# Start-up order of the first image load against the vector engine's zero fills

A Trainium2 kernel in raw Bass, reviewed for correctness before it was run.

## The reference

~~~python
import numpy as np
import jax
import jax.numpy as jnp
def _softmax(x, axis=-1):
    return jax.nn.softmax(x, axis=axis)
def _gelu(x):
    return jax.nn.gelu(x, approximate=True)
def _silu(x):
    return jax.nn.silu(x)
def _sigmoid(x):
    return jax.nn.sigmoid(x)
def _layernorm(x, axis=-1, eps=1e-05):
    m = jnp.mean(x, axis=axis, keepdims=True)
    v = jnp.var(x, axis=axis, keepdims=True)
    return (x - m) / jnp.sqrt(v + eps)
def _scatter_add(tgt, idx, src, axis=0):
    return tgt.at[idx].add(src)
def _segment_sum(src, seg, n):
    return jax.ops.segment_sum(src, seg, n)
kernel_name = 'mk_metaformer_d2_conv_nhwc256_r4_5b2418'
def setup_inputs(seed: int=0):
    np.random.seed(seed)
    _w = jnp.asarray
    def _rec_inputs():
        import jax
        import jax.numpy as jnp
        _gk = jax.random.key(seed)
        x = -0.0002023 + 1 * jax.random.normal(jax.random.fold_in(_gk, 1), (8, 56, 56, 64), jnp.float32)
        return x
    x = _rec_inputs()
    def _L0_conv_setup():
        import jax, jax.numpy as jnp
        import numpy as np
        GAMMA = 2.0
        EPS = 1e-12
        key = jax.random.key(seed)
        k1, k2 = jax.random.split(key)
        B, H, W_, C = (8, 56, 56, 64)
        x = jax.random.normal(k1, (B, H, W_, C), dtype=jnp.float32)
        W = jax.random.normal(k2, (C, C), dtype=jnp.float32) * 0.05
        return {'x': x, 'W': W}
    _L0_conv_all = _L0_conv_setup()
    _L0_conv_in = {k: v for k, v in _L0_conv_all.items() if k in ('W',)}
    del _L0_conv_all
    def _L0_ffn_setup():
        import jax, jax.numpy as jnp
        import numpy as np
        D_MODEL = 64
        N_EXPERTS = 16
        HIDDEN = 128
        SCALE = 0.02
        key = jax.random.key(seed)
        ks = jax.random.split(key, 5)
        x = jax.random.normal(ks[0], (4, 2048, D_MODEL), dtype=jnp.float32)
        gate_w = jax.random.normal(ks[1], (D_MODEL, N_EXPERTS), dtype=jnp.float32) * SCALE
        gate_b = jnp.zeros((N_EXPERTS,), dtype=jnp.float32)
        w1 = jax.random.normal(ks[2], (N_EXPERTS, D_MODEL, HIDDEN), dtype=jnp.float32) * SCALE
        w2 = jax.random.normal(ks[3], (N_EXPERTS, D_MODEL, HIDDEN), dtype=jnp.float32) * SCALE
        w3 = jax.random.normal(ks[4], (N_EXPERTS, HIDDEN, D_MODEL), dtype=jnp.float32) * SCALE
        return {'x': x, 'gate_w': gate_w, 'gate_b': gate_b, 'w1': w1, 'w2': w2, 'w3': w3}
    _L0_ffn_all = _L0_ffn_setup()
    _L0_ffn_in = {k: v for k, v in _L0_ffn_all.items() if k in ('gate_w', 'gate_b', 'w1', 'w2', 'w3')}
    del _L0_ffn_all
    def _L1_conv_setup():
        import jax, jax.numpy as jnp
        import numpy as np
        from jax import lax
        K_SIZE = 3
        STRIDE = 1
        PADDING = 1
        def _dcnv2(x, offset_w, offset_b, dcn_weight):
            k, stride, padding = (K_SIZE, STRIDE, PADDING)
            N, H, W, C = x.shape
            kk = k * k
            om = lax.conv_general_dilated(x, offset_w, window_strides=(stride, stride), padding='SAME', dimension_numbers=('NHWC', 'HWIO', 'NHWC')) + offset_b
            offset = om[..., :2 * kk]
            mask = jax.nn.sigmoid(om[..., 2 * kk:])
            oH = (H + 2 * padding - (k - 1)) // stride
            oW = (W + 2 * padding - (k - 1)) // stride
            pad_x = jnp.pad(x, ((0, 0), (padding, padding + 1), (padding, padding + 1), (0, 0)))
            base_y = jnp.arange(oH, dtype=x.dtype) * stride + padding
            base_x = jnp.arange(oW, dtype=x.dtype) * stride + padding
            kr = jnp.arange(k, dtype=x.dtype) - (k - 1) / 2.0
            inner_y = jnp.repeat(kr, k)
            inner_x = jnp.tile(kr, k)
            off_yx = offset.reshape(N, oH, oW, kk, 2)
            pos_y = base_y[None, :, None, None] + inner_y[None, None, None, :] + off_yx[..., 0]
            pos_x = base_x[None, None, :, None] + inner_x[None, None, None, :] + off_yx[..., 1]
            pos_y = jnp.clip(pos_y, 0.0, H + 2 * padding - 1.0)
            pos_x = jnp.clip(pos_x, 0.0, W + 2 * padding - 1.0)
            y1 = jnp.floor(pos_y)
            x1 = jnp.floor(pos_x)
            y1i = y1.astype(jnp.int32)
            x1i = x1.astype(jnp.int32)
            y2i = y1i + 1
            x2i = x1i + 1
            gather = jax.vmap(lambda px, yi, xi: px[yi, xi])
            v1 = gather(pad_x, y1i, x1i)
            v2 = gather(pad_x, y1i, x2i)
            v3 = gather(pad_x, y2i, x1i)
            v4 = gather(pad_x, y2i, x2i)
            lh = (pos_y - y1)[..., None]
            lw = (pos_x - x1)[..., None]
            hh = 1.0 - lh
            hw = 1.0 - lw
            value = (hh * hw * v1 + hh * lw * v2 + lh * hw * v3 + lh * lw * v4) * mask[..., None]
            value = jnp.transpose(value, (0, 1, 2, 4, 3)).reshape(N, oH, oW, C * kk)
            w = jnp.transpose(dcn_weight, (1, 2, 3, 0)).reshape(C * kk, -1)
            return jnp.einsum('nhwc,cf->nhwf', value, w)
        key = jax.random.key(seed)
        k1, k2, k3 = jax.random.split(key, 3)
        x = jax.random.normal(k1, (4, 16, 16, 64), dtype=jnp.float32)
        offset_w = jax.random.normal(k2, (3, 3, 64, 27), dtype=jnp.float32) * 0.01
        offset_b = jnp.zeros((1, 1, 1, 27), dtype=jnp.float32)
        dcn_weight = jax.random.normal(k3, (64, 64, 3, 3), dtype=jnp.float32) * 0.02
        return {'x': x, 'offset_w': offset_w, 'offset_b': offset_b, 'dcn_weight': dcn_weight}
    _L1_conv_all = _L1_conv_setup()
    _L1_conv_in = {k: v for k, v in _L1_conv_all.items() if k in ('offset_w', 'offset_b', 'dcn_weight')}
    del _L1_conv_all
    def _L1_ffn_setup():
        import jax, jax.numpy as jnp
        import numpy as np
        B, S, D = (8, 1024, 64)
        H = 4 * D
        CAPACITY = 0.5
        key = jax.random.key(seed)
        ks = jax.random.split(key, 6)
        x = jax.random.normal(ks[0], (B, S, D), dtype=jnp.float32)
        attention_mask = jnp.zeros((B, 1, 1, S), dtype=jnp.float32)
        wr = jax.random.normal(ks[1], (D, 1), dtype=jnp.float32) * 0.02
        br = jnp.zeros((1,), dtype=jnp.float32)
        w1 = jax.random.normal(ks[2], (D, H), dtype=jnp.float32) * 0.02
        b1 = jnp.zeros((H,), dtype=jnp.float32)
        w2 = jax.random.normal(ks[3], (H, D), dtype=jnp.float32) * 0.02
        b2 = jnp.zeros((D,), dtype=jnp.float32)
        return {'x': x, 'attention_mask': attention_mask, 'wr': wr, 'br': br, 'w1': w1, 'b1': b1, 'w2': w2, 'b2': b2}
    _L1_ffn_all = _L1_ffn_setup()
    _L1_ffn_in = {k: v for k, v in _L1_ffn_all.items() if k in ('attention_mask', 'wr', 'br', 'w1', 'b1', 'w2', 'b2')}
    del _L1_ffn_all
    return {'x': x, 'L0_conv_W': _L0_conv_in['W'], 'L0_ffn_gate_w': _L0_ffn_in['gate_w'], 'L0_ffn_gate_b': _L0_ffn_in['gate_b'], 'L0_ffn_w1': _L0_ffn_in['w1'], 'L0_ffn_w2': _L0_ffn_in['w2'], 'L0_ffn_w3': _L0_ffn_in['w3'], 'L1_conv_offset_w': _L1_conv_in['offset_w'], 'L1_conv_offset_b': _L1_conv_in['offset_b'], 'L1_conv_dcn_weight': _L1_conv_in['dcn_weight'], 'L1_ffn_attention_mask': _L1_ffn_in['attention_mask'], 'L1_ffn_wr': _L1_ffn_in['wr'], 'L1_ffn_br': _L1_ffn_in['br'], 'L1_ffn_w1': _L1_ffn_in['w1'], 'L1_ffn_b1': _L1_ffn_in['b1'], 'L1_ffn_w2': _L1_ffn_in['w2'], 'L1_ffn_b2': _L1_ffn_in['b2']}
def reference(x, L0_conv_W, L0_ffn_gate_w, L0_ffn_gate_b, L0_ffn_w1, L0_ffn_w2, L0_ffn_w3, L1_conv_offset_w, L1_conv_offset_b, L1_conv_dcn_weight, L1_ffn_attention_mask, L1_ffn_wr, L1_ffn_br, L1_ffn_w1, L1_ffn_b1, L1_ffn_w2, L1_ffn_b2):
    import jax
    import jax.numpy as jnp
    def _L0_conv_ref(x, W):
        import jax, jax.numpy as jnp
        import numpy as np
        GAMMA = 2.0
        EPS = 1e-12
        B, H, Wd, C = x.shape
        hw = H * Wd
        t = jnp.einsum('bhwc,cd->bhwd', x, W).reshape(B, hw, C)
        xf = x.reshape(B, hw, C)
        inv_norm = jax.lax.rsqrt(jnp.maximum(jnp.sum(xf * xf, axis=-1, keepdims=True), EPS))
        xn = xf * inv_norm
        sim = jnp.einsum('bic,bjc->bij', xn, xn)
        sim = jnp.power(jax.nn.relu(sim), GAMMA)
        y = jnp.einsum('bij,bjc->bic', sim, t)
        return y.reshape(B, H, Wd, C)
    def _L0_ffn_ref(x, gate_w, gate_b, w1, w2, w3):
        import jax, jax.numpy as jnp
        import numpy as np
        D_MODEL = 64
        N_EXPERTS = 16
        HIDDEN = 128
        SCALE = 0.02
        n_experts = w1.shape[0]
        logits = jnp.einsum('bsd,de->bse', x, gate_w) + gate_b
        probs = jax.nn.softmax(logits, axis=-1)
        top_probs, top_idx = jax.lax.top_k(probs, 2)
        top_probs = top_probs / jnp.sum(top_probs, axis=-1, keepdims=True)
        dispatch = jnp.sum(jax.nn.one_hot(top_idx, n_experts, dtype=x.dtype) * top_probs[..., None], axis=-2)
        h1 = jnp.einsum('bsd,edh->bseh', x, w1)
        h2 = jnp.einsum('bsd,edh->bseh', x, w2)
        hidden = jax.nn.silu(h1) * h2
        expert_out = jnp.einsum('bseh,eho->bseo', hidden, w3)
        return jnp.einsum('bseo,bse->bso', expert_out, dispatch)
    def _L1_conv_ref(x, offset_w, offset_b, dcn_weight):
        import jax, jax.numpy as jnp
        import numpy as np
        from jax import lax
        K_SIZE = 3
        STRIDE = 1
        PADDING = 1
        def _dcnv2(x, offset_w, offset_b, dcn_weight):
            k, stride, padding = (K_SIZE, STRIDE, PADDING)
            N, H, W, C = x.shape
            kk = k * k
            om = lax.conv_general_dilated(x, offset_w, window_strides=(stride, stride), padding='SAME', dimension_numbers=('NHWC', 'HWIO', 'NHWC')) + offset_b
            offset = om[..., :2 * kk]
            mask = jax.nn.sigmoid(om[..., 2 * kk:])
            oH = (H + 2 * padding - (k - 1)) // stride
            oW = (W + 2 * padding - (k - 1)) // stride
            pad_x = jnp.pad(x, ((0, 0), (padding, padding + 1), (padding, padding + 1), (0, 0)))
            base_y = jnp.arange(oH, dtype=x.dtype) * stride + padding
            base_x = jnp.arange(oW, dtype=x.dtype) * stride + padding
            kr = jnp.arange(k, dtype=x.dtype) - (k - 1) / 2.0
            inner_y = jnp.repeat(kr, k)
            inner_x = jnp.tile(kr, k)
            off_yx = offset.reshape(N, oH, oW, kk, 2)
            pos_y = base_y[None, :, None, None] + inner_y[None, None, None, :] + off_yx[..., 0]
            pos_x = base_x[None, None, :, None] + inner_x[None, None, None, :] + off_yx[..., 1]
            pos_y = jnp.clip(pos_y, 0.0, H + 2 * padding - 1.0)
            pos_x = jnp.clip(pos_x, 0.0, W + 2 * padding - 1.0)
            y1 = jnp.floor(pos_y)
            x1 = jnp.floor(pos_x)
            y1i = y1.astype(jnp.int32)
            x1i = x1.astype(jnp.int32)
            y2i = y1i + 1
            x2i = x1i + 1
            gather = jax.vmap(lambda px, yi, xi: px[yi, xi])
            v1 = gather(pad_x, y1i, x1i)
            v2 = gather(pad_x, y1i, x2i)
            v3 = gather(pad_x, y2i, x1i)
            v4 = gather(pad_x, y2i, x2i)
            lh = (pos_y - y1)[..., None]
            lw = (pos_x - x1)[..., None]
            hh = 1.0 - lh
            hw = 1.0 - lw
            value = (hh * hw * v1 + hh * lw * v2 + lh * hw * v3 + lh * lw * v4) * mask[..., None]
            value = jnp.transpose(value, (0, 1, 2, 4, 3)).reshape(N, oH, oW, C * kk)
            w = jnp.transpose(dcn_weight, (1, 2, 3, 0)).reshape(C * kk, -1)
            return jnp.einsum('nhwc,cf->nhwf', value, w)
        return _dcnv2(x, offset_w, offset_b, dcn_weight)
    def _L1_ffn_ref(x, attention_mask, wr, br, w1, b1, w2, b2):
        import jax, jax.numpy as jnp
        import numpy as np
        B, S, D = (8, 1024, 64)
        H = 4 * D
        CAPACITY = 0.5
        b, s, d = x.shape
        weights = (jnp.einsum('bsd,do->bso', x, wr) + br)[..., 0]
        k = max(1, int(CAPACITY * s))
        kk = k - 1 if k > 1 else 1
        _, idx = jax.lax.top_k(weights, k)
        sel_idx = idx[:, :kk]
        sel = jnp.take_along_axis(x, sel_idx[:, :, None], axis=1)
        h = jax.nn.gelu(jnp.einsum('bkd,dh->bkh', sel, w1) + b1)
        y = jnp.einsum('bkh,hd->bkd', h, w2) + b2
        w_sel = jnp.take_along_axis(weights, sel_idx, axis=1)
        y = y * w_sel[..., None]
        batch_idx = jnp.arange(b)[:, None]
        processed = jnp.zeros_like(x).at[batch_idx, sel_idx].set(y)
        return processed + x
    def _gn(v, G=32, eps=1e-05):
        B_, H_, W_, C_ = v.shape
        g = v.reshape(B_, H_, W_, G, C_ // G)
        m = jnp.mean(g, axis=(1, 2, 4), keepdims=True)
        s = jnp.var(g, axis=(1, 2, 4), keepdims=True)
        return ((g - m) / jnp.sqrt(s + eps)).reshape(v.shape)
    def _ln_c(v, eps=1e-06):
        m = jnp.mean(v, axis=-1, keepdims=True)
        s = jnp.var(v, axis=-1, keepdims=True)
        return (v - m) / jnp.sqrt(s + eps)
    def _ln_t(v, eps=1e-05):
        m = jnp.mean(v, axis=-1, keepdims=True)
        s = jnp.var(v, axis=-1, keepdims=True)
        return (v - m) / jnp.sqrt(s + eps)
    def _to_tokens(v):
        B_, H_, W_, C_ = v.shape
        return v.reshape(B_, H_ * W_, C_)
    def _from_tokens(t, like):
        return t.reshape(like.shape)
    x = x + _L0_conv_ref(_ln_c(x), L0_conv_W)
    t = _to_tokens(x)
    t = t + _L0_ffn_ref(_ln_t(t), L0_ffn_gate_w, L0_ffn_gate_b, L0_ffn_w1, L0_ffn_w2, L0_ffn_w3)
    x = _from_tokens(t, x)
    x = x + _L1_conv_ref(_ln_c(x), L1_conv_offset_w, L1_conv_offset_b, L1_conv_dcn_weight)
    t = _to_tokens(x)
    t = t + _L1_ffn_ref(_ln_t(t), L1_ffn_attention_mask, L1_ffn_wr, L1_ffn_br, L1_ffn_w1, L1_ffn_b1, L1_ffn_w2, L1_ffn_b2)
    x = _from_tokens(t, x)
    return x
_drawn_inputs = setup_inputs
def setup_inputs(seed=0):
    import zlib
    import numpy as np
    out = dict(_drawn_inputs(seed))
    spreads = {'L0_ffn_gate_b': (0.0, 0.8),
     'L1_conv_offset_b': (0.0, 0.482),
     'L1_ffn_b1': (0.0, 0.8),
     'L1_ffn_b2': (0.0, 0.8)}
    factors = {'L0_ffn_gate_w': 8.0,
     'L0_ffn_w1': 8.0,
     'L0_ffn_w2': 8.0,
     'L0_ffn_w3': 8.0,
     'L1_ffn_wr': 8.0,
     'L1_ffn_w1': 8.0,
     'L1_ffn_w2': 8.0}
    for name, (base, spread) in spreads.items():
        noise = np.random.default_rng([zlib.crc32(name.encode()), seed]).standard_normal(out[name].shape)
        drawn = base * np.exp(spread * noise) if base else spread * noise
        out[name] = jnp.asarray(drawn.astype(out[name].dtype))
    for name, factor in factors.items():
        out[name] = (out[name] * factor).astype(out[name].dtype)
    return out
~~~

## The kernel before

This version passed the check below.

Parts that the change does not touch are left out, as marked.

~~~python
from contextlib import ExitStack
import numpy as np
import concourse.bass as bass
from concourse import mybir
ACT_STEPS = (0, 3, 6)
MIX_SAMPLE, MIX_EVAC, MIX_ADD, MIX_WEIGH = (0, 2, 4, 6), (1, 3, 5), 7, (2, 3, 4, 6, 7)
MOE_SAMPLE, MOE_EVAC, MOE_ADD, MOE_WEIGH = (0, 2, 4, 6), (2, 4, 6), 7, (1, 3, 4, 5, 7)
GEO_EVAC = ((1, 3), (1, 5), (1, 7), (2, 1), (2, 3), (2, 5), (2, 7))
LAST_NORM = (8, 10, 12, 14, 18, 21)
LAST_FINAL = (20, 20, 21, 22, 22, 23, 24)
FFN_EVAC = ((11, 1), (11, 3), (11, 5), (11, 7), (12, 1), (12, 3), (12, 5))
NORM_DVE, NORM_ACT = (0, 2, 6), (0, 3, 5)
def metaformer_kernel(nc, x, conv_w, gate_w, gate_b, w1, w2, w3, off_w, off_b, dcn_w, wr, br, f1, fb1, f2, fb2,
                      ident_in, grid_in, rank_in, pick_in, tri_in, bits_in, out):
    f32, f16, i32, u32 = mybir.dt.float32, mybir.dt.float16, mybir.dt.int32, mybir.dt.uint32
    ALU, ACT, AX = mybir.AluOpType, mybir.ActivationFunctionType, mybir.AxisListType
    B, H, W, C = x.shape
    N = H * W
    TP = 128
    T = -(-N // TP)
    REM = N - (T - 1) * TP
    RP = 2 * W
    RT = N // RP
    E, HID = w1.shape[0], w1.shape[2]
    FH = f1.shape[1]
    TAPS = 9
    CT = 4
    CW = CT * RP
    NCH = RT // CT
    IWS, I0S = (384, 400), (0, 1536)
    JB = 4
    SPB = 2 * JB
    BPH = -(-T // JB)
    FULL = BPH - 1
    SPH = 2 * T
    SPI = 2 * SPH
    OC = 32
    SIDE = W + 2
    XS = 256.0
    KTOP = int(0.5 * N) - 1
    ROUNDS, NTRY = 11, 7
    LNC_EPS, LNT_EPS = 1e-6, 1e-5
    MOE1, MOE2, GATE, OFF, FFN1, ROUTE = range(6)
    NW = 6
    ACT_N = len(ACT_STEPS)
    DVE_STEPS = tuple(u for u in range(SPB) if u not in ACT_STEPS)
    DVE_N = len(DVE_STEPS)
    tables = [nc.dram_tensor(f"corner_table{q}", [SIDE * SIDE, 4 * C], f32).ap() for q in range(2)]
    rows_dram = [nc.dram_tensor(f"rows_scratch{q}", [N, C], f32).ap() for q in range(2)]
    grid_dram = nc.dram_tensor("grid_scratch", [N, 2 * TAPS], f32).ap()
    x3_dram = nc.dram_tensor("x3_scratch", [B, N, C], f32).ap()
    yw_dram = nc.dram_tensor("yw_scratch", [B - 1, N, C], f32).ap()
    ctx = ExitStack()
    with ctx:
        def sb(name, shape, dt=f32):
            return ctx.enter_context(nc.sbuf_tensor(name, shape, dt))
# ... lines 57 to 97 left out
        def routed(flat):
            return flat[0:RP, 0:RT * C].rearrange("p (t c) -> p t c", c=C)
        xin_flat, xln_flat, x1_flat, yw_flat = (sb(n, [128, RT * C]) for n in ("xin", "xln", "x1", "yw"))
        xin, xln, x1, fc = tokens_of(xin_flat), tokens_of(xln_flat), tokens_of(x1_flat), tokens_of(yw_flat)
        yw = routed(yw_flat)
        xm = sb("xm", [TP, T, C])
# ... lines 104 to 114 left out
        IWM = max(IWS)
# ... lines 116 to 134 left out
        G = sb("G", [128, 2, 4 * TAPS * C])
# ... lines 136 to 144 left out
        key, eqf, tot, run, pre = (small_flat[0:RP, i * (B - 1) * RT:(i + 1) * (B - 1) * RT] for i in range(5))
        sel = sb("sel", [RP, B, RT])
        eq16 = sb("eq16", [RP, B * RT], f16)
        cand = sb("cand", [RP, NTRY * B], i32)
        got7 = sb("got7", [RP, NTRY * B])
        kf = sb("kf", [RP, 8, B])
        ki = sb("ki", [RP, 3, B], i32)
        cnt16 = sb("cnt16", [RP, NTRY * B], f16)
        PS = [ctx.enter_context(nc.psum_tensor(f"PS{i}", [128, 2, 512], f32)) for i in range(4)]
        S = [PS[0][:, 0, :], PS[0][:, 1, :], PS[1][:, 0, :], PS[1][:, 1, :]]
        Y0, Y1, D0, D1 = PS[2][:, 0, :], PS[2][:, 1, :], PS[3][:, 0, :], PS[3][:, 1, :]
        s = {n: ctx.enter_context(nc.semaphore(n)) for n in """
            w_loaded w_staged  amax_done amax_red stage_zero table_zeroed const_done
            x_loaded x1_added
            n_centered n_squared n_var n_std n_scaled n_cast n_split n_tr n_cm
            a_centered a_squared a_var a_std a_scaled a_cast a_split a_tr a_cm
            g_centered g_squared g_var g_std g_scaled g_cast g_split g_tr g_cm
            f_centered f_squared f_var f_std f_scaled f_cast f_split f_tr f_cm
            sim_done relu_done sq_act sq_dve mixed z_ready y_done
            logits_done sm_shift sm_exp disp_split disp_tr disp_cm
            up_done silu_done hid_done share_done share_ready down_done scaled_done ytm_done x2_added
            geo_ln om_done om_ready om_tr om_taken idx_ready geo_done rows_written grid_ready
            table_written gath0 gath1 valued val_tr val_ready conv_done conv_ready dcn_done conv_added
            fup_done gelu_done fdown_done fout_read tdown_done tout_read yw_done skip_added x3_stored yw_stored
            count_in count_done tie_in tie_done x3_back0 x3_back1 yw_back0 yw_back1 bias_zero ident_loaded fin_ready out_stored0
            out_stored1""".split()}
        gath = (s["gath0"], s["gath1"])
        BODIES, GROUP = 2 * BPH, 14
        NLATE = T - FULL - 2 * NCH
        PREV, LAST = B - 2, B - 1
        ACT_H = FULL * ACT_N + 1
        DVE_H = FULL * DVE_N + 1
        V, A, P, GP = nc.vector, nc.scalar, nc.tensor, nc.gpsimd
        block = ctx.enter_context(nc.Block())
        def bc(ap, axis, n):
            v = ap.unsqueeze(axis)
            shape = list(v.shape)
            shape[axis] = n
            return v.to_broadcast(shape)
        def route_dram(t, k):
            return t[bass.ds(k, 1), :, :].rearrange("a (t p) c -> p (a t) c", p=RP)
        def whole_tiles(t):
            return t[0:(T - 1) * TP, :].rearrange("(t p) c -> p t c", p=TP)
        def last_tile(t):
            return t[(T - 1) * TP:N, :]
        def tile_rows(t):
            return TP if t < T - 1 else REM
        def tiles_of(c):
            return range(c // 2 * 7 + c % 2 * 4, T if c == NCH - 1 else (c + 1) // 2 * 7 + (c + 1) % 2 * 4)
        def start(c):
            return tiles_of(c).start * TP
        def width(c):
            return min(tiles_of(c).stop * TP, N) - start(c)
        def span(c):
            return slice(start(c), start(c) + width(c))
        def tiles(c):
            return slice(tiles_of(c).start, tiles_of(c).stop)
        def map_pieces(c):
            got, n = [], c * CW
            while n < (c + 1) * CW:
                rows = min(TP - n % TP, (c + 1) * CW - n)
                got.append((n // TP, n % TP, rows, n - c * CW))
                n += rows
            return got
        def steps(jh):
            return SPB if jh < FULL else 2
        def square_act(half_no, jh, u):
            return half_no * ACT_H + jh * ACT_N + ACT_STEPS.index(u) + 1
        def square_dve(half_no, jh, u):
            return half_no * DVE_H + jh * DVE_N + DVE_STEPS.index(u) + 1
        def y_tiles(half, m):
            return ((range(0, 6), range(6, 12)), (range(12, 19), range(19, T)))[half][m]
        def squares_taken(half_no, n):
            return 2 * half_no + n - 1
        def quarter(q):
            return slice(q * T // 4, (q + 1) * T // 4)
        def quarters_of(c):
            return [q for q in range(4) if tiles_of(c).stop <= quarter(q).stop][0] + 1
        def map_quarters(c):
            return [q for q in range(4) if map_pieces(c)[-1][0] < quarter(q).stop][0] + 1
        def late_tile(j):
            return FULL + 2 * NCH + j
        def moe_tile(c, i):
            return FULL + 2 * c + i
        def token_form(b, t):
            return b == LAST or FULL <= t < FULL + 2 * NCH
        def column_tiles(b, t):
            return b * (T - 2 * NCH) + (t + 1 if t < FULL else t + 1 - 2 * NCH)
        @block.sync
        def _(sp):
            x_flat = x.rearrange("b h w c -> b (h w) c")
            def load_x(k):
                sp.dma_start(xin[:, 0:T - 1, :], whole_tiles(x_flat[k])).then_inc(s["x_loaded"], 16)
                sp.dma_start(xin[0:REM, T - 1, :], last_tile(x_flat[k])).then_inc(s["x_loaded"], 16)
            def write_table(k):
                rows = rows_dram[k % 2]
                sp.wait_ge(s["geo_ln"], 4 * (k + 1))
                sp.dma_start(whole_tiles(rows), xln[:, 0:T - 1, :]).then_inc(s["rows_written"], 16)
                sp.dma_start(last_tile(rows), xln[0:REM, T - 1, :]).then_inc(s["rows_written"], 16)
                sp.wait_ge(s["rows_written"], 32 * (k + 1))
                tv = tables[k % 2].rearrange("(y x) (s c) -> y x s c", x=SIDE, c=C)
                for slot, (dy, dx) in enumerate(((1, 1), (1, 0), (0, 1), (0, 0))):
                    sp.dma_start(tv[dy:dy + H, dx:dx + W, slot, :], rows.rearrange("(y x) c -> y x c", x=W)).then_inc(s["table_written"], 16)
            def store_x3(f):
                sp.wait_ge(s["skip_added"], 4 * (f + 1))
                sp.dma_start(whole_tiles(x3_dram[f]), xB[f % 2][:, 0:T - 1, :]).then_inc(s["x3_stored"], 16)
                sp.dma_start(last_tile(x3_dram[f]), xB[f % 2][0:REM, T - 1, :]).then_inc(s["x3_stored"], 16)
            def store_yw(f):
                sp.wait_ge(s["yw_done"], f + 1)
                sp.dma_start(route_dram(yw_dram, f), yw).then_inc(s["yw_stored"], 16)
            sp.wait_ge(s["bias_zero"], 1)
            load_x(0)
            sp.dma_start(ident[:, :], ident_in).then_inc(s["ident_loaded"], 16)
            loads = [(ident2[0:C, :], ident_in[0:C, 0:C]), (ident2[C:128, :], ident_in[0:C, 0:C]),
                     (rank[:, :], rank_in[0:1, :].to_broadcast([TP, E])), (w_mix[:, :], conv_w),
                     (w3s[:, :, :], w3.rearrange("e h c -> h e c")),
                     (gbias[:, :], gate_b.to_broadcast([TP, E])), *[(obias[i * OC:i * OC + 27, :], off_b) for i in range(4)],
                     (dcn[:, 0:TAPS // 2, :], dcn_w[0:(TAPS - 1) * C, :].rearrange("(n k) c -> k n c", k=128)),
                     (dcn[C:128, TAPS // 2, :], dcn_w[(TAPS - 1) * C:TAPS * C, :]),
                     (brc[:, :], br.to_broadcast([RP, 1])), (fb1c[:, :], fb1.rearrange("(m p) o -> p (m o)", p=128)),
                     (f2s[:, :, :], f2.rearrange("(m k) c -> k m c", m=2)),
                     (fb2r[:, :], fb2.to_broadcast([RP, C]))]
            with nc.allow_non_contiguous_dma(reason="small constants"):
                for dst, src in loads:
                    sp.dma_start(dst, src).then_inc(s["w_loaded"], 16)
            for w, dst in ((w1, stage), (w2, stage2)):
                for h in range(2):
                    sp.dma_start(dst[h * C:(h + 1) * C, 0:E * HID].rearrange("c (e h) -> c e h", e=E),
                                 w.rearrange("e c h -> c e h")).then_inc(s["w_staged"], 16)
            with nc.allow_non_contiguous_dma(reason="small weights"):
                for h in range(2):
                    r = slice(h * C, (h + 1) * C)
                    for dst, src in ((stage3[r, 0:E], gate_w), (stage3[r, 768:769], wr), (stage3[r, 1024:1024 + FH], f1),
                                     (stage3[r, 64:64 + TAPS * OC].rearrange("c (t o) -> c t o", o=OC)[:, :, 0:27],
                                      off_w.rearrange("(t c) o -> c t o", c=C))):
                        sp.dma_start(dst, src).then_inc(s["w_staged"], 16)
            sp.dma_start(stage3[0:RP, 1280:1280 + RP], tri_in).then_inc(s["w_staged"], 16)
            sp.dma_start(stage3[0:RP, 1408:1408 + bits_in.shape[1]], bits_in).then_inc(s["w_staged"], 16)
            sp.dma_start(stage3[0:2 * E, 1536:1536 + E * C], pick_in).then_inc(s["w_staged"], 16)
            sp.wait_ge(s["stage_zero"], 1)
            parts = range(0, SIDE * SIDE * 4 * C // 128, 1682)
            for table in tables:
                tz = table.rearrange("e n -> (e n)").rearrange("(p n) -> p n", p=128)
                for a in parts:
                    sp.dma_start(tz[:, a:a + 1682], stage[:, 0:1682]).then_inc(s["table_zeroed"], 16)
            sp.wait_ge(s["table_zeroed"], 32 * len(parts))
            with nc.allow_non_contiguous_dma(reason="positions, once"):
                sp.dma_start(grid_dram.rearrange("(t p) o -> p t o", p=RP), grid_in).then_inc(s["grid_ready"], 16)
                sp.wait_ge(s["grid_ready"], 16)
                sp.dma_start(grid[:, 0:T - 1, :], whole_tiles(grid_dram)).then_inc(s["grid_ready"], 16)
                sp.dma_start(grid[0:REM, T - 1, :], last_tile(grid_dram)).then_inc(s["grid_ready"], 16)
            def image(k):
                if k >= 1:
                    write_table(k - 1)
                if k >= 2:
                    store_x3(k - 2)
                if k + 1 < B:
                    sp.wait_ge(s["x1_added"], 4 * (k + 1))
                    load_x(k + 1)
                if k >= 2:
                    store_yw(k - 2)
            for k in range(B):
                image(k)
            write_table(B - 1)
            store_x3(B - 2)
            store_yw(B - 2)
            sp.wait_ge(s["geo_done"], 2 * B)
            sp.wait_ge(s["table_written"], B * 64)
            sp.wait_ge(s["x3_stored"], 32 * (B - 1))
            sp.wait_ge(s["yw_stored"], 16 * (B - 1))
            o = out.rearrange("b h w c -> b (h w) c")
            def load_back(k):
                q = k % 2
                if k >= 2:
                    sp.wait_ge(s[f"out_stored{q}"], 16 * (k // 2))
                sp.dma_start(fin_x[q], route_dram(x3_dram, k)).then_inc(s[f"x3_back{q}"], 16)
                sp.dma_start(fin_y[q], route_dram(yw_dram, k)).then_inc(s[f"yw_back{q}"], 16)
            load_back(0)
            for k in range(B - 1):
                if k + 1 < B - 1:
                    load_back(k + 1)
                sp.wait_ge(s["fin_ready"], k + 1)
                sp.dma_start(route_dram(o, k), fin_x[k % 2]).then_inc(s[f"out_stored{k % 2}"], 16)
            q = LAST % 2
            sp.wait_ge(s["skip_added"], 4 * LAST + NCH)
            sp.dma_start(whole_tiles(x3_dram[LAST]), xB[q][:, 0:T - 1, :]).then_inc(s["x3_stored"], 16)
            sp.dma_start(last_tile(x3_dram[LAST]), xB[q][0:REM, T - 1, :]).then_inc(s["x3_stored"], 16)
            sp.wait_ge(s["x3_stored"], 32 * B)
            sp.wait_ge(s[f"out_stored{q}"], 16 * (LAST // 2))
            sp.dma_start(fin_x[q], route_dram(x3_dram, LAST)).then_inc(s[f"x3_back{q}"], 16)
            sp.wait_ge(s["fin_ready"], B)
            sp.dma_start(route_dram(o, LAST), fin_x[q]).then_inc(s[f"out_stored{q}"], 16)
            for q in range(2):
                sp.wait_ge(s[f"out_stored{q}"], 16 * ((B + 1 - q) // 2))
        @block.gpsimd
        def _(pool):
            pool.wait_ge(s["amax_done"], 1)
            GP.partition_all_reduce(amax_all[:, :], amax[:, :], 128, bass.bass_isa.ReduceOp.max).then_inc(s["amax_red"], 1)
            for b in range(B):
                pool.wait_ge(s["table_written"], (b + 1) * 64)
                for t in range(T):
                    if t in (0, GROUP):
                        pool.wait_ge(s["idx_ready"], 2 * b + 1 + t // GROUP)
                    n, rows = b * T + t, tile_rows(t)
                    if n >= 2:
                        pool.wait_ge(s["valued"], n - 1)
                    for tap in range(TAPS):
                        col = t * TAPS + tap
                        GP.indirect_dma_start(G[0:rows, n % 2, tap * 4 * C:(tap + 1) * 4 * C], None, tables[b % 2],
                                              bass.IndirectOffsetOnAxis(ap=index[0:rows, col:col + 1], axis=0)).then_inc(gath[n % 2], 16)
        @block.vector
        def _(dve):
            red = lambda o, i, op=ALU.add: V.tensor_reduce(o, i, AX.X, op)
            def scales(a, b):
                V.tensor_scalar(amax_all[:, a:b], amax_all[:, a:b], 1e-30, None, ALU.max)
                dve.drain()
                V.tensor_scalar(descale[:, a:b].bitcast(i32), amax_all[:, a:b].bitcast(i32), 0x7F800000, None, ALU.bitwise_and)
                dve.drain()
                V.tensor_scalar(wscale[:, a:b].bitcast(i32), descale[:, a:b].bitcast(i32), -1.0, float(262 << 23), ALU.mult, ALU.add)
                dve.drain()
                V.tensor_scalar(descale[:, a:b], descale[:, a:b], 1.0 / (256.0 * XS), None, ALU.mult)
                dve.drain()
            def magnitudes(tensors):
                for col, src in tensors:
# ... lines 369 to 448 left out
            def norm_piece(k, n):
# ... lines 450 to 457 left out
                for q in range(4):
                    if n == q:
                        red(st[:, 2, 0, quarter(q)], xin[:, quarter(q), :])
                    if n == 4 + q:
                        ln_center("n", xm, xin, 2, q)
                    if n == 11 + q:
                        ln_square_sum("n", k, tmp, 2, q)
# ... lines 465 to 621 left out
            def mixer(k):
                for half in range(2):
# ... lines 624 to 648 left out
                    for m in range(2):
                        dve.wait_ge(s["y_done"], k * 4 + half * 2 + m + 1)
                        ts = y_tiles(half, m)
                        r = slice(ts.start, ts.stop)
                        V.tensor_tensor(x1[:, r, :], xin[:, r, :], (D1, Y1)[m][0:TP, 0:len(ts) * C].rearrange("p (t c) -> p t c", c=C),
                                        ALU.add).then_inc(s["x1_added"], 1)
            def gate(k):
# ... lines 656 to 682 left out
                tt(p, p, bc(r, 2, E), ALU.mult)
                first_max(o1, m1, p)
                V.scalar_tensor_tensor(p, o1, -2.0, p, ALU.mult, ALU.add)
                dve.drain()
                first_max(o2, m2, p)
                tt(den, m1, m2, ALU.add)
                V.reciprocal(r, den)
                dve.drain()
                V.scalar_tensor_tensor(m1, m1, XS, r, ALU.mult, ALU.mult)
                V.scalar_tensor_tensor(m2, m2, XS, r, ALU.mult, ALU.mult)
                dve.drain()
                V.tensor_tensor(o1, o1, bc(m1, 2, E), ALU.mult)
                V.tensor_tensor(o2, o2, bc(m2, 2, E), ALU.mult)
                dve.drain()
                tt(disp[:, :, :], o1, o2, ALU.add)
                V.tensor_copy(dsplit[:, :, 0:E], disp[:, :, :])
                dve.drain()
                V.tensor_tensor(dsplit[:, :, E:2 * E], disp[:, :, :], dsplit[:, :, 0:E], ALU.subtract).then_inc(s["disp_split"], 1)
            def experts_chunk(k, c):
                n0 = k * (NCH * E) + c * E
                p0 = k * (NCH * E // 2) + c * (E // 2)
                w = width(c)
                def scale_pair(p):
                    dve.wait_ge(s["share_ready"], p0 + p + 1)
                    dve.wait_ge(s["down_done"], p0 + p + 1)
                    V.tensor_tensor(scaled_y[:, p % 2, 0:w], Y0[:, 0:w], share[:, p % 2, 0:w], ALU.mult).then_inc(s["scaled_done"], 1)
                for e in range(E):
                    dve.wait_ge(s["silu_done"], n0 + e + 1)
                    V.scalar_tensor_tensor(hid[:, e % 4, 0:w], S[2 + e % 2][:, 0:w], descale[:, MOE2:MOE2 + 1], silu[:, e % 2, 0:w],
                                           ALU.mult, ALU.mult).then_inc(s["hid_done"], 1)
                    if k >= 1 and e % 8 == MOE_ADD:
                        sample_add(k - 1, moe_tile(c, e // 8))
                    if e % 2 and e > 1:
                        scale_pair(e // 2 - 1)
                    for piece in range(5):
                        if k >= 1 and e % 8 == MOE_WEIGH[piece]:
                            weigh(k - 1, moe_tile(c, e // 8) + 1, piece)
                    if k >= 2 and c == 0 and e == 8:
                        ffn_weigh(k - 2)
                    for m in range(3):
                        if k + 1 < B and e % 8 == NORM_DVE[m]:
                            norm_piece(k + 1, 6 * c + 3 * (e // 8) + m)
                scale_pair(E // 2 - 1)
                dve.wait_ge(s["ytm_done"], k * NCH + c + 1)
                y = D1[0:TP, :].rearrange("p (t h c) -> p t h c", t=CT, h=2)
                r, n = tiles(c), len(tiles_of(c))
                V.tensor_tensor(x1[:, r, :], x1[:, r, :], y[:, 0:n, 0, :], ALU.add)
                dve.drain()
                if k >= 2 and c == 0:
                    dve.wait_ge(s["x3_stored"], 32 * (k - 1))
                V.tensor_tensor(xB[k % 2][:, r, :], x1[:, r, :], y[:, 0:n, 1, :], ALU.add).then_inc(s["x2_added"], 1)
            def ffn_bias(f):
                dve.wait_ge(s["fdown_done"], f + 1)
                w = w_all[:, f, :]
                V.tensor_scalar(w, D1[0:RP, 448:448 + RT], descale[0:RP, ROUTE:ROUTE + 1], brc[:, 0:1], ALU.mult, ALU.add)
                for i, bank in enumerate((Y0, Y1, D0, D1)):
                    t0, t1 = i * 2 * CT, min((i + 1) * 2 * CT, RT)
                    ins = V.tensor_tensor(yw[:, t0:t1, :], bank[0:RP, 0:(t1 - t0) * C].rearrange("p (t c) -> p t c", c=C),
                                          bc(fb2r[:, :], 1, t1 - t0), ALU.add)
                ins.then_inc(s["fout_read"], 1)
            def ffn_weigh(f):
                dve.drain()
                w = w_all[:, f, :]
                V.tensor_tensor(yw[:, :, :], yw[:, :, :], bc(w, 2, C), ALU.mult).then_inc(s["yw_done"], 1)
            def rounds_prepare():
                V.memset(bits_f[:, :, :], 0.0)
                V.memset(incs[:, :, :], 0.0)
                dve.drain()
                V.tensor_copy(bits_f[:, 0, :], powers[:, 0:1].to_broadcast([RP, NTRY]))
                V.tensor_copy(incs[:, 0, 0:1], powers[:, 0:1])
                for o in range(2):
                    low = powers[:, 7 + 2 * o:48:9]
                    V.tensor_copy(incs[:, 1 + o::2, :], bc(low, 2, NTRY))
                    for v in range(NTRY):
                        V.tensor_scalar(bits_f[:, 1 + o::2, v], low, float(v + 1), None, ALU.mult)
                dve.drain()
                V.tensor_copy(bits[:, :, :], bits_f[:, :, :])
                dve.drain()
            def image(k):
                mixer(k)
                dve.drain()
                ln_sum(x1[:, :, :], 0)
                ln_mean(0)
                for q in range(4):
                    ln_center("a", xm, x1, 0, q)
                if k >= 1:
                    weigh(k - 1, FULL, 0)
                    weigh(k - 1, FULL, 1)
                    sample_add(k - 1, FULL - 1)
                for q in range(4):
                    ln_square_sum("a", k, tmp, 0, q)
                ln_var("a", 0, LNT_EPS)
                if k >= 1:
                    weigh(k - 1, FULL, 2)
                ln_invert("a", k, 0)
                for q in range(4):
                    ln_scale("a", xm, 0, q)
                if k >= 1:
                    weigh(k - 1, FULL, 3)
                for q in range(4):
                    split_l("a", k, 0, q)
                if k >= 1:
                    weigh(k - 1, FULL, 4)
                gate(k)
                if k >= 2:
                    ffn_bias(k - 2)
                for c in range(NCH):
                    experts_chunk(k, c)
                geo_start(k)
            V.memset(table_cell[:, :], 0.0)
            V.memset(xin[:, T - 1, :], 0.0)
            V.memset(stage3[:, 0:1280], 0.0)
            V.memset(obias[:, :], 0.0).then_inc(s["bias_zero"], 1)
            V.memset(grid[:, T - 1, :], 0.0)
            V.memset(om[:, :, :], 0.0)
            dve.wait_ge(s["ident_loaded"], 16)
            V.tensor_copy(ident16[:, :], ident[:, :])
            for n in range(6 * NCH):
                norm_piece(0, n)
            V.memset(padded[:, :], 0.0)
            V.memset(zero16[:, :], 0.0)
            V.memset(ones16[:, :], 1.0)
            V.memset(pick[:, :], 0.0)
            V.memset(dcn[0:C, TAPS // 2, :], 0.0)
            dve.wait_ge(s["w_staged"], 16 * 15)
            dve.wait_ge(s["w_loaded"], 16 * 16)
            weights = ((MOE1, w1h[:, :], w1l[:, :], stage[:, 0:E * HID]), (MOE2, w2h[:, :], w2l[:, :], stage2[:, 0:E * HID]),
                       (GATE, gateh[:, :], gatel[:, :], stage3[:, 0:E]), (OFF, offh[:, :], offl[:, :], stage3[:, 64:64 + TAPS * OC]),
                       (FFN1, f1h[:, :], f1l[:, :], stage3[:, 1024:1024 + FH]), (ROUTE, wrh[:, 0:1], wrl[:, 0:1], stage3[:, 768:769]))
            magnitudes([(col, src) for col, _h, _l, src in weights])
            V.tensor_copy(tri16[:, :], stage3[0:RP, 1280:1280 + RP])
            V.tensor_copy(powers[:, :], stage3[0:RP, 1408:1408 + 48])
            V.tensor_copy(pick[0:2 * E, :], stage3[0:2 * E, 1536:1536 + E * C])
            dve.drain()
            V.memset(cnt16[:, :], 0.0).then_inc(s["amax_done"], 1)
            dve.wait_ge(s["amax_red"], 1)
            scales(0, NW)
            for col, h, l, src in weights:
                V.tensor_scalar(h, src, wscale[:, col:col + 1], None, ALU.mult)
            dve.drain()
            for col, h, l, src in weights:
                V.scalar_tensor_tensor(l, src, wscale[:, col:col + 1], h, ALU.mult, ALU.subtract)
            dve.drain()
            V.memset(cnt16[:, :], 0.0).then_inc(s["const_done"], 1)
            V.memset(stage[:, :], 0.0).then_inc(s["stage_zero"], 1)
            rounds_prepare()
            for k in range(B):
                image(k)
            for j in range(BPH + 2):
                for u in range(SPB):
                    geo_prepare(LAST, j, u)
                    if j < NLATE and u == MIX_ADD:
                        sample_add(PREV, late_tile(j))
                    for piece in range(5):
                        if j < NLATE - 1 and MIX_WEIGH[piece] == u:
                            weigh(PREV, late_tile(j) + 1, piece)
            def views(b0, nb):
                f = lambda v: v[:, 0:nb * RT].rearrange("p (b t) -> p b t", b=nb)
                img = slice(b0, b0 + nb)
                return f, w_all[:, img, :], [kf[:, i, img] for i in range(8)], [ki[:, i, img] for i in range(3)], S[0][0:RP, :]
            def choose_start(b0, nb, n):
                f, w, (sgn, kth, got, *_r), (now, *_i), ps = views(b0, nb)
                V.tensor_scalar(f(hit), w, 0.0, None, ALU.is_ge)
                V.memset(now, 0.0)
                dve.drain()
                tokens(cnt16[:, 0:nb], f(hit))
                dve.wait_ge(s["count_done"], n + 1)
                V.tensor_scalar(got, ps[:, 0:nb], float(KTOP), None, ALU.is_ge)
                dve.drain()
                V.tensor_scalar(sgn, got, 2.0, -1.0, ALU.mult, ALU.add)
                V.tensor_scalar(kth, got, float(KTOP - (N - KTOP + 1)), float(N - KTOP + 1), ALU.mult, ALU.add)
                dve.drain()
                V.tensor_tensor(f(key), w, bc(sgn, 2, RT), ALU.mult)
            def tokens(dst, src):
                with nc.allow_low_precision("counts up to RT are exact in float16"):
                    red(dst, src).then_inc(s["count_in"], 1)
            def round_try(b0, nb, i):
                f, _w, _kf, (now, *_i), _ps = views(b0, nb)
                c7 = cand[:, 0:NTRY * nb].rearrange("p (b c) -> p b c", b=nb)
                dve.drain()
                V.tensor_tensor(c7, bc(now, 2, NTRY), bits[:, bass.ds(i, 1), :].to_broadcast([RP, nb, NTRY]), ALU.bitwise_or)
                dve.drain()
                h7 = hit[:, 0:NTRY * nb * RT].rearrange("p (b c t) -> p b c t", b=nb, c=NTRY)
                V.tensor_tensor(h7, bc(f(key), 2, NTRY), bc(c7.bitcast(f32), 3, RT), ALU.is_ge)
                dve.drain()
                tokens(cnt16[:, 0:NTRY * nb], hit[:, 0:NTRY * nb * RT].rearrange("p (c t) -> p c t", t=RT))
            def round_take(b0, nb, i, n):
                _f, _w, (_sgn, kth, *_r), (now, add, *_i), ps = views(b0, nb)
                g7 = got7[:, 0:NTRY * nb].rearrange("p (b c) -> p b c", b=nb)
                dve.wait_ge(s["count_done"], n + i + 2)
                V.tensor_tensor(g7, ps[:, 0:NTRY * nb].rearrange("p (b c) -> p b c", b=nb), bc(kth, 2, NTRY), ALU.is_ge)
                dve.drain()
                V.tensor_tensor(g7, g7, incs[:, bass.ds(i, 1), :].to_broadcast([RP, nb, NTRY]), ALU.mult)
                dve.drain()
                with nc.allow_low_precision("three bits of an integer are exact"):
                    red(add, g7)
                dve.drain()
                V.tensor_tensor(now, now, add, ALU.bitwise_or)
            def choose_end(b0, nb, n):
                f, w, (sgn, _k, _g, thr, need, *_r), (now, *_i), ps = views(b0, nb)
                chosen = sel[:, b0:b0 + nb, :]
                dve.drain()
                V.tensor_tensor(thr, now.bitcast(f32), sgn, ALU.mult)
                dve.drain()
                V.tensor_tensor(chosen, w, bc(thr, 2, RT), ALU.is_gt)
                V.tensor_tensor(f(eqf), w, bc(thr, 2, RT), ALU.is_equal)
                dve.drain()
                V.tensor_copy(eq16[:, 0:nb * RT], eqf[:, 0:nb * RT])
                tokens(cnt16[:, 0:nb], chosen)
                dve.wait_ge(s["count_done"], n + ROUNDS + 2)
                V.tensor_scalar(need, ps[:, 0:nb], -1.0, float(KTOP), ALU.mult, ALU.add).then_inc(s["tie_in"], 1)
                dve.wait_ge(s["tie_done"], 1 if n == 0 else 2)
                V.tensor_copy(pre[:, 0:nb * RT], S[0][0:RP, 0:nb * RT])
                V.tensor_copy(tot[:, 0:nb * RT], S[1][0:RP, 0:nb * RT])
                dve.drain()
                a, o = f(tot), f(run)
                V.memset(o[:, :, 0:1], 0.0)
                V.tensor_copy(o[:, :, 1:RT], a[:, :, 0:RT - 1])
                dve.drain()
                a, o = o, a
                for sh in (1, 2, 4, 8, 16):
# ... lines 904 to 1016 left out
        def _(act):
# ... lines 1018 to 1054 left out
            def offsets_tm(i, g):
# ... lines 1056 to 1059 left out
                def taken(o, func):
                    even, odd = ps[:, 0:4:2, :, o], ps[:, 1:2 * n_odd:2, :, o]
                    at = lambda first, n, count: om[:, GROUP * g + first:GROUP * g + first + 7 * (n - 1) + count, o]
                    for i in range(2):
                        A.activation(at(7 * i, 1, 3), even[:, i, 0:3, :], func)
                        A.activation(at(7 * i + 3, 1, 1)[0:REM], even[0:REM, i, 3:4, :], func)
                    for i in range(n_odd):
                        A.activation(at(7 * i + 3, 1, 1)[REM:TP], odd[REM:TP, i, 0:1, :], func)
                        ins = A.activation(at(7 * i + 4, 1, 3), odd[:, i, 1:4, :], func)
                    return ins
# ... lines 1070 to 1257 left out
        def _(pe):
# ... lines 1259 to 1316 left out
            def offsets(i, g, taps):
# ... lines 1318 to 1322 left out
                for tap in taps:
                    for w in (offh, offl):
                        for m in range(nt):
                            y, at = 8 * (4 * g + m) + tap // 3, m % 2 * REM
                            ins = mm(D1[m * OC:(m + 1) * OC, at:at + CW].rearrange("p (y x) -> p y x", x=W), w[:, tap * OC:(tap + 1) * OC],
                                     pad_v[:, y:y + 8, tap % 3:tap % 3 + W], tap == 0 and w is offh, tap == TAPS - 1 and w is offl)
# ... lines 1329 to 1609 left out
def kernel(**inputs):
# ... lines 1611 to 1615 left out
    B, H, W, C = a["x"].shape
    T, TP, E = H // 2, 2 * W, a["L0_ffn_w1"].shape[0]
# ... lines 1618 to 1627 left out
    arrays = {
# ... lines 1629 to 1635 left out
        "rank_in": _np.tile(_np.arange(E, 0, -1, dtype=_np.float32), (TP, 1)), "pick_in": pick.reshape(2 * E, E * C),
        "tri_in": _np.triu(_np.ones((TP, TP), _np.float32), 1),
        "bits_in": _np.tile(_np.concatenate([tries.ravel(), adds.ravel()]).astype(_np.float32), (TP, 1)),
    }
    nc = _bacc.Bacc("TRN2", target_bir_lowering=False, num_devices=1)
    args = {n: nc.dram_tensor(n, v.shape, _mybir.dt.from_np(v.dtype), kind="ExternalInput").ap() for n, v in arrays.items()}
    out = nc.dram_tensor("out", (B, H, W, C), _mybir.dt.float32, kind="ExternalOutput").ap()
# ... lines 1643 to 1646 left out
~~~

## The change

The first image's load and the identity matrix are issued at once, instead of waiting for the vector engine to finish its start-up memsets. To allow this, the memset of the last token tile of `xin` is narrowed to the partitions the load never writes, so the load and the fill touch different bytes. A drain after that memset orders it before the first layer norm, which used to be ordered through the load itself. The remaining constant loads still wait for `bias_zero`, because some of them write into buffers that the memsets clear.

~~~diff
--- before.py
+++ after.py
@@ -251,11 +251,11 @@
                 sp.dma_start(last_tile(x3_dram[f]), xB[f % 2][0:REM, T - 1, :]).then_inc(s["x3_stored"], 16)
             def store_yw(f):
                 sp.wait_ge(s["yw_done"], f + 1)
                 sp.dma_start(route_dram(yw_dram, f), yw).then_inc(s["yw_stored"], 16)
-            sp.wait_ge(s["bias_zero"], 1)
             load_x(0)
             sp.dma_start(ident[:, :], ident_in).then_inc(s["ident_loaded"], 16)
+            sp.wait_ge(s["bias_zero"], 1)
             loads = [(ident2[0:C, :], ident_in[0:C, 0:C]), (ident2[C:128, :], ident_in[0:C, 0:C]),
                      (rank[:, :], rank_in[0:1, :].to_broadcast([TP, E])), (w_mix[:, :], conv_w),
                      (w3s[:, :, :], w3.rearrange("e h c -> h e c")),
                      (gbias[:, :], gate_b.to_broadcast([TP, E])), *[(obias[i * OC:i * OC + 27, :], off_b) for i in range(4)],
@@ -789,9 +789,10 @@
                 for c in range(NCH):
                     experts_chunk(k, c)
                 geo_start(k)
             V.memset(table_cell[:, :], 0.0)
-            V.memset(xin[:, T - 1, :], 0.0)
+            V.memset(xin[REM:TP, T - 1, :], 0.0)
+            dve.drain()
             V.memset(stage3[:, 0:1280], 0.0)
             V.memset(obias[:, :], 0.0).then_inc(s["bias_zero"], 1)
             V.memset(grid[:, T - 1, :], 0.0)
             V.memset(om[:, :, :], 0.0)
~~~

## The check

The check is the build for the chip, then a run in the instruction-level simulator with its race detector on. The run must end, and the outputs must be finite and agree with the reference within bounds. The ways it can end:

A. it passes
B. a data race: two accesses to the same memory (SBUF, PSUM or DRAM) that nothing orders, a PSUM bank conflict among them
C. a semaphore race: a wait that different increments can meet, or an increment or clear that is not ordered with a wait and can change what the wait sees
D. deadlock or hang: instructions wait on each other for ever, whether the build finds the cycle, the simulator stops, or the run times out
E. NaN or inf turns up in an output or on the way
F. wrong values: finite, but they differ from the reference by more than the check allows
G. a read of memory that was never written or still holds another tile's data, or an access out of bounds
H. the build refuses the kernel: no space, an operand or instruction that the hardware rules do not allow, or a check of the builder such as low-precision accumulation
I. the chip stops the program with an error

## The review, before the run

The sizes come first. N = 56·56 = 3136, TP = 128, T = 25 and REM = 3136 − 24·128 = 64.

**Load against memset on `xin` (highest risk).** `load_x(0)` no longer waits for the vector engine.
- It writes `xin[:, 0:T - 1, :]`, which is tiles 0–23 on all partitions, and `xin[0:REM, T - 1, :]`, which is tile 24 on partitions 0–63.
- The new memset writes `xin[REM:TP, T - 1, :]`, which is tile 24 on partitions 64–127.
- The three regions are disjoint and together cover 25 tiles on 128 partitions. No byte has two writers, and no byte stays NaN when `red(st[:, 2, 0, quarter(q)], xin[:, quarter(q), :])` reads all 128 partitions.
- The old full-width memset would have overlapped the second DMA on partitions 0–63; the narrowing removes that.

A detector that compared only free-dimension ranges would still complain. The passing version already has the same pattern: `V.memset(dcn[0:C, TAPS // 2, :], 0.0)` runs before the wait on `w_loaded`, while a DMA may be filling `dcn[C:128, TAPS // 2, :]`. Those are the same columns on the other partition half, and it passed.

**Memset against the first reads of `xin`.** Before, the chain was memset, `bias_zero`, load, `x_loaded`, read. That chain is gone, since `x_loaded` now says nothing about the vector engine. The readers shown are the `red` and `ln_center("n", xm, xin, 2, q)` in `norm_piece`, and the `x1` add in `mixer`, all on the vector engine. Same-engine order alone does not make a read after write safe; the Trainium skill's VectorE page says so. The added `dve.drain()` sits between the memset and all of them. It also covers the `table_cell` memset in front of it.

**Other engines reading `xin`.** A scalar or tensor engine reader that waited only on `x_loaded` would now race with the memset. The scalar and tensor engine code is largely omitted. The shown vector code does the centering from `xin` into `xm` and signals through the `n_` semaphores, so later stages should see `xm`. This hidden code deserves the least trust.

**`ident`.** It is issued before `bias_zero` now. The memsets ahead of `bias_zero` write `table_cell`, `xin`, `stage3` and `obias`. `ident` is live together with the staged data and `xin`, so an alias with them is implausible. The vector engine's read still follows `dve.wait_ge(s["ident_loaded"], 16)`.

**`stage3` and `obias`.** Their DMAs come later in the sync engine's stream than the moved `sp.wait_ge(s["bias_zero"], 1)`. The increment still rides on the `obias` memset, after the `stage3` memset, as in the passing version. The untouched zeros, such as columns 27–31 of each offset tap, are read after `w_staged` or `w_loaded`, whose DMAs all follow that wait. That ordering survives.

**`grid`, `om`.** Their memsets come after `bias_zero` in both versions. `grid` loads follow `stage_zero`, so nothing changes there.

**Later images.** `load_x(k + 1)` writes only partitions 0–63 of tile 24, so the zeros on 64–127 persist as before. It still waits for `x1_added` at 4·(k+1).

**Counts.** `load_x(0)` gives `x_loaded` 32, `ident_loaded` gets 16 and `bias_zero` gets 1. No increment was added or removed.

**Deadlock.** The vector engine reaches the `bias_zero` increment without any wait. The sync engine then goes on, so no cycle exists.

**Build rules.** The memset starts at partition 64 and spans 64 partitions. The kernel already uses `[REM:TP]` operands in `taken`. It has no SBUF inputs, so the two-input quadrant hazard does not arise.

**Numerics.** The same values reach every byte as before.

Chances: A 94%, B 3%, C 0.5%, D 0.5%, E 0.5%, F 0.5%, G 0.5%, H 0.4%, I 0.1%.

Forecast: A

## The result

The version passed the check. It also gave the right result on a Trainium2 chip.

## An earlier try

An earlier version of this change failed with a data race:

~~~text
RaceCondition: Single-core race (core 0)
READ(xin) without proper synchronization with prior op WRITE(xin) which is DVE instruction #2, but this READ is only synchronized with DVE instructions through #0.
Prior Instruction I-5897 : DVE Memset out=[dt.float32@xin_set+116224:[[1792, 64], [1, 64]]] mode=Const constant=0 
Current Instruction I-5908 : DVE TensorReduce out=[dt.float32@st_set+418:[[600, 128], [1, 7]]] in=[dt.float32@xin_set+1152:[[1792, 128], [64, 7], [1, 64]]] op=AluOpType.add axis=AxisListType.X 
~~~

From that version to this one:

~~~diff
--- before.py
+++ after.py
@@ -785,18 +785,19 @@
                     weigh(k - 1, FULL, 4)
                 gate(k)
                 if k >= 2:
                     ffn_bias(k - 2)
                 for c in range(NCH):
                     experts_chunk(k, c)
                 geo_start(k)
             V.memset(table_cell[:, :], 0.0)
             V.memset(xin[REM:TP, T - 1, :], 0.0)
+            dve.drain()
             V.memset(stage3[:, 0:1280], 0.0)
             V.memset(obias[:, :], 0.0).then_inc(s["bias_zero"], 1)
             V.memset(grid[:, T - 1, :], 0.0)
             V.memset(om[:, :, :], 0.0)
             dve.wait_ge(s["ident_loaded"], 16)
             V.tensor_copy(ident16[:, :], ident[:, :])
             for n in range(6 * NCH):
                 norm_piece(0, n)
             V.memset(padded[:, :], 0.0)
~~~

## Which parts matter

Each of these was run through the same check:

- the change without its part at lines 255 to 258 (from `sp.wait_ge(s["bias_zero"], 1)`) of the kernel before: passed the check
- the change without its part at lines 793 to 793 (from `V.memset(xin[:, T - 1, :], 0.0)`) of the kernel before: failed with a data race ("RaceCondition: Single-core race (core 0) / WRITE(xin) without proper synchronization with prior op WRITE(xin) which is DVE instruction #2, but this WRITE is only synchronized with DVE instructions through #0. The current op is SDMA packets on HWDGE queue of SP (qSPDynamicHW) engines 0,1,2,3,4,5,6,7,8,9,10,11,12,13,14,15 (#1 on engine 0). / Prior Instruction I-5897 : DVE Memset out=[dt.float32@xin_set+1536:[[1792, 128], [1, 64]]] mode=Const constant=0 ")

## Why

The change removes one ordering chain and must replace it in two places. In the kernel before, the sync engine waited for `bias_zero`, which the vector engine raises on the `obias` memset, after the `xin` memset. Only then was the first image loaded. A read that waited for the load was therefore also behind the memset. With `load_x(0)` ahead of the wait, both the load and the reads lose that link.

**Load against memset.** With N = 3136, T = 25 and REM = 64, the second DMA of `load_x(0)` writes `xin[0:REM, T - 1, :]`, which is tile 24 on partitions 0–63. The memset is now `V.memset(xin[REM:TP, T - 1, :], 0.0)`, tile 24 on partitions 64–127. Nothing orders the two, and nothing needs to, because they share no byte.

The run with the part at line 793 left out decides this. The detector reported a WRITE of `xin` by SDMA packets on SP's queue against a memset with `[[1792, 128], [1, 64]]` at offset 1536. That is tile 24 on all 128 partitions, since 24·64 = 1536. By the regions, only the last-tile DMA overlaps it. That part also holds the drain, but a drain on the vector engine would not hold back the sync engine's DMA.

**Memset against first read.** The reads cover all partitions, as in `red(st[:, 2, 0, quarter(q)], xin[:, quarter(q), :])`. Quarter 3 is tiles 18 to 24, so it takes in the memset's bytes. The added `dve.drain()` puts the memset before it.

The earlier try had the narrowed memset and no drain, and it failed there. Its memset starts at 116224 = 64·1792 + 1536, which is partition 64, tile 24. Its reduce starts at 1152 = 18·64 and spans seven tiles, which is quarter 3. The message says that the read is "only synchronized with DVE instructions through #0", so program order on one engine did not count as an order. The wait `dve.wait_ge(s["ident_loaded"], 16)` stood between the two and did not help, because after the move that semaphore no longer implies anything about the memset.

**Coverage.** The two DMAs and the memset together fill 25 tiles on 128 partitions, so the reduce meets no unwritten byte. The later `load_x` loads leave partitions 64–127 of tile 24 alone, so they do not overwrite the zeros. Dropping the memset altogether would leave those bytes unwritten (not run).

**What still needs `bias_zero`.** The `obias` loads and the `stage3` loads overlap buffers that the vector engine clears, and both still come after `sp.wait_ge(s["bias_zero"], 1)`. Moving that wait below the loads would let the `obias` DMAs collide with `V.memset(obias[:, :], 0.0)` (not run). The only non-image DMA moved ahead is into `ident`, which none of the four memsets up to that increment names.

**Counts.** No increment was added or removed, and the vector engine reaches `bias_zero` without a wait in the code shown.

The run with the wait left in its old place also passed. The narrower memset and the drain are therefore harmless by themselves; they are needed because of the move. The evidence does not show whether the earlier load saves time. Readers of `xin` in the lines left out cannot be checked by reading here; the passing runs are what covers them.

## On a chip

The version also gave the right result on a Trainium2 chip, so no difference between simulator and chip is left to explain here, though no count of chip runs is shown. The earlier try has no chip run shown; the Trainium skill's page "VectorE: DVE Perf Modes" measures stale same-engine reads between consecutive instructions, and one intervening vector instruction removed them there. Several memsets and a copy stand between this memset and the reduce, so the chip might have read the right values; that is not run.

## The review in hindsight

The forecast was right. The deciding step was to notice that the old order ran through the load: "That chain is gone, since `x_loaded` now says nothing about the vector engine." From there the review asked for a new order between the memset and the vector engine's own reads, and found it in `dve.drain()`. The earlier try, which lacked only that line, failed at exactly that pair.

The other deciding step was working out the three regions with REM = 64 and noting that the "old full-width memset would have overlapped the second DMA on partitions 0–63". The run with that part left out failed with that overlap.

It also tested its doubt about the detector's precision against `dcn`, where a memset and a DMA that nothing in the code shown orders with it already shared columns on opposite partition halves in a version that passed. One refinement was available: only quarter 3, tiles 18 to 24, reads the memset's bytes, so the drain is needed before that reduce and not before the first three.

## What to carry to other kernels

When a DMA is moved ahead of a semaphore wait, list everything that was ordered through that wait, including two instructions of the same engine that were ordered only by way of the DMA's completion. Check that the fill and the load no longer share a byte, by partitions as well as columns. Then check that the filling engine has its own drain or semaphore wait before it reads the filled bytes, since program order on the vector engine is not enough, and that any other engine that reads them waits for the fill as well as for the load.
